# Issue of the value-spread DMAs moved from the sync queue to the scalar engine's stream in the transformer phase

A Trainium2 kernel in raw Bass, reviewed for correctness before it was run.

## The reference

~~~python
import numpy as np
import jax
import jax.numpy as jnp
def _softmax(x, axis=-1):
    return jax.nn.softmax(x, axis=axis)
def _gelu(x):
    return jax.nn.gelu(x, approximate=True)
def _silu(x):
    return jax.nn.silu(x)
def _sigmoid(x):
    return jax.nn.sigmoid(x)
def _layernorm(x, axis=-1, eps=1e-05):
    m = jnp.mean(x, axis=axis, keepdims=True)
    v = jnp.var(x, axis=axis, keepdims=True)
    return (x - m) / jnp.sqrt(v + eps)
def _scatter_add(tgt, idx, src, axis=0):
    return tgt.at[idx].add(src)
def _segment_sum(src, seg, n):
    return jax.ops.segment_sum(src, seg, n)
kernel_name = 'mk_recurrent_d1_jaxref_r8_9fa15f'
def setup_inputs(seed: int=0):
    np.random.seed(seed)
    _w = jnp.asarray
    def _L0_attn_setup():
        import jax, jax.numpy as jnp
        import numpy as np
        DM, EXP, N, K, FRAC = (128, 2, 16, 4, 16)
        D = DM * EXP
        DTR = D // FRAC
        EPS = 1e-06
        def _mamba_block(x, rms_w, in_W, in_b, conv_w, conv_b, A_log, dbc_W, dbc_b, dup_W, dup_b, out_W, out_b):
            residual = x
            h = x * jax.lax.rsqrt(jnp.mean(x * x, axis=-1, keepdims=True) + EPS) * rms_w
            proj = h @ in_W + in_b
            x1, g = (proj[..., :D], proj[..., D:])
            xt = jnp.transpose(x1, (0, 2, 1))
            xc = jax.lax.conv_general_dilated(xt, conv_w[:, None, :], window_strides=(1,), padding=[(K - 1, 0)], feature_group_count=D, dimension_numbers=('NCH', 'OIH', 'NCH'))
            xc = xc + conv_b[:, None]
            x1 = jax.nn.silu(jnp.transpose(xc, (0, 2, 1)))
            A = -jnp.exp(A_log)
            dbc = x1 @ dbc_W + dbc_b
            delta, Bm, Cm = (dbc[..., :DTR], dbc[..., DTR:DTR + N], dbc[..., DTR + N:])
            delta = jax.nn.softplus(delta @ dup_W + dup_b)
            A_disc = jnp.exp(delta[..., None] * A)
            B_x = delta[..., None] * Bm[:, :, None, :] * x1[..., None]
            Ad_t = jnp.transpose(A_disc, (1, 0, 2, 3))
            Bx_t = jnp.transpose(B_x, (1, 0, 2, 3))
            def step(hc, inp):
                a, b = inp
                hc = a * hc + b
                return (hc, hc)
            h0 = jnp.zeros((x.shape[0], D, N), x1.dtype)
            _, hs = jax.lax.scan(step, h0, (Ad_t, Bx_t))
            y = jnp.einsum('tbdn,btn->btd', hs, Cm)
            y = jax.nn.silu(g) * y
            out = y @ out_W + out_b
            return out + residual
        key = jax.random.key(seed)
        ks = jax.random.split(key, 12)
        s = lambda fan: 1.0 / np.sqrt(fan)
        x = jax.random.normal(ks[0], (2, 128, DM), jnp.float32)
        rms_w = jnp.ones((DM,), jnp.float32)
        in_W = jax.random.normal(ks[1], (DM, 2 * D), jnp.float32) * s(DM)
        in_b = jax.random.normal(ks[2], (2 * D,), jnp.float32) * s(DM)
        conv_w = jax.random.normal(ks[3], (D, K), jnp.float32) * s(K)
        conv_b = jax.random.normal(ks[4], (D,), jnp.float32) * s(K)
        A_log = jnp.log(jnp.tile(jnp.arange(1, N + 1, dtype=jnp.float32), (D, 1)))
        dbc_W = jax.random.normal(ks[5], (D, DTR + 2 * N), jnp.float32) * s(D)
        dbc_b = jax.random.normal(ks[6], (DTR + 2 * N,), jnp.float32) * s(D)
        dup_W = jax.random.normal(ks[7], (DTR, D), jnp.float32) * s(DTR)
        dup_b = jax.random.normal(ks[8], (D,), jnp.float32) * s(DTR)
        out_W = jax.random.normal(ks[9], (D, DM), jnp.float32) * s(D)
        out_b = jax.random.normal(ks[10], (DM,), jnp.float32) * s(D)
        return dict(x=x, rms_w=rms_w, in_W=in_W, in_b=in_b, conv_w=conv_w, conv_b=conv_b, A_log=A_log, dbc_W=dbc_W, dbc_b=dbc_b, dup_W=dup_W, dup_b=dup_b, out_W=out_W, out_b=out_b)
    _L0_attn_in = _L0_attn_setup()
    def _L0_ffn_setup():
        import jax, jax.numpy as jnp
        import numpy as np
        DIM = 128
        DEPTH = 6
        HEADS = 16
        DIM_HEAD = 64
        WINDOW = 32
        INNER = HEADS * DIM_HEAD
        DIM_INNER = int(DIM * 4 * 2 / 3)
        QK_SCALE = 8.0
        def shift_tokens(t):
            a, s = jnp.split(t, 2, -1)
            s = jnp.pad(s, ((0, 0), (1, 0), (0, 0)))[:, :-1]
            return jnp.concatenate([a, s], -1)
        def l2norm(t):
            return t / jnp.maximum(jnp.linalg.norm(t, axis=-1, keepdims=True), 1e-12)
        def rotate_half(x):
            x1, x2 = jnp.split(x, 2, -1)
            return jnp.concatenate([-x2, x1], -1)
        def rotary_tables(n):
            half = jnp.arange(0, DIM_HEAD, 2, dtype=jnp.float32)
            inv_freq = 1.0 / 10000.0 ** (half / DIM_HEAD)
            t = jnp.arange(n, dtype=jnp.float32)
            freqs = t[:, None] * inv_freq[None, :]
            freqs = jnp.concatenate([freqs, freqs], -1)
            base_scale = (half + 0.4 * DIM_HEAD) / (1.4 * DIM_HEAD)
            power = (t - n // 2) / (WINDOW // 2)
            scale = base_scale[None, :] ** power[:, None]
            scale = jnp.concatenate([scale, scale], -1)
            return (freqs, scale)
        def local_attention(q, k, v):
            b, h, n, d = q.shape
            w = WINDOW
            nw = n // w
            bq = q.reshape(b, h, nw, w, d)
            bk = k.reshape(b, h, nw, w, d)
            bv = v.reshape(b, h, nw, w, d)
            def look(t):
                p = jnp.pad(t, ((0, 0), (0, 0), (1, 0), (0, 0), (0, 0)))
                return jnp.concatenate([p[:, :, :nw], p[:, :, 1:]], axis=3)
            bk2, bv2 = (look(bk), look(bv))
            seq = jnp.arange(n).reshape(nw, w)
            seq_p = jnp.pad(seq, ((1, 0), (0, 0)), constant_values=-1)
            jt = jnp.concatenate([seq_p[:nw], seq_p[1:]], axis=1)
            it = seq[:, :, None]
            jb = jt[:, None, :]
            mask = (it < jb) | (it > jb + w) | (jb == -1)
            sim = jnp.einsum('bhwie,bhwje->bhwij', bq, bk2) * QK_SCALE
            sim = jnp.where(mask, -jnp.finfo(sim.dtype).max, sim)
            attn = jax.nn.softmax(sim, -1)
            out = jnp.einsum('bhwij,bhwje->bhwie', attn, bv2)
            return out.reshape(b, h, n, d)
        def attn_layer(x, Wqkv, qs, ksc, Wo):
            b, n, _ = x.shape
            qkv = x @ Wqkv
            q, k, v = jnp.split(qkv, 3, -1)
            sh = lambda t: t.reshape(b, n, HEADS, DIM_HEAD).transpose(0, 2, 1, 3)
            q, k, v = (sh(q), sh(k), sh(v))
            q = l2norm(q) * qs
            k = l2norm(k) * ksc
            freqs, scale = rotary_tables(n)
            cos, sin = (jnp.cos(freqs), jnp.sin(freqs))
            q = q * cos * scale + rotate_half(q) * sin * scale
            inv = 1.0 / scale
            k = k * cos * inv + rotate_half(k) * sin * inv
            out = local_attention(q, k, v)
            out = out.transpose(0, 2, 1, 3).reshape(b, n, INNER)
            return out @ Wo
        def ffn_layer(x, g, bln, W1, b1, W2, b2):
            mu = x.mean(-1, keepdims=True)
            var = ((x - mu) ** 2).mean(-1, keepdims=True)
            xn = (x - mu) / jnp.sqrt(var + 1e-05) * g + bln
            hg = xn @ W1 + b1
            a, gate = jnp.split(hg, 2, -1)
            return a * jax.nn.gelu(gate, approximate=False) @ W2 + b2
        key = jax.random.key(seed)
        ks = jax.random.split(key, 8)
        B, N = (2, 256)
        init = lambda k, shape: jax.random.normal(k, shape, jnp.float32) * 0.02
        return {'x': jax.random.normal(ks[0], (B, N, DIM), jnp.float32), 'Wqkv': init(ks[1], (DEPTH, DIM, 3 * INNER)), 'q_scale': jnp.ones((DEPTH, DIM_HEAD), jnp.float32), 'k_scale': jnp.ones((DEPTH, DIM_HEAD), jnp.float32), 'Wo': init(ks[2], (DEPTH, INNER, DIM)), 'ln_g': jnp.ones((DEPTH, DIM), jnp.float32), 'ln_b': jnp.zeros((DEPTH, DIM), jnp.float32), 'W1': init(ks[3], (DEPTH, DIM, 2 * DIM_INNER)), 'b1': jnp.zeros((DEPTH, 2 * DIM_INNER), jnp.float32), 'W2': init(ks[4], (DEPTH, DIM_INNER, DIM)), 'b2': jnp.zeros((DEPTH, DIM), jnp.float32)}
    _L0_ffn_in = _L0_ffn_setup()
    _d = {'L0_attn_x': _L0_attn_in['x'], 'L0_attn_rms_w': _L0_attn_in['rms_w'], 'L0_attn_in_W': _L0_attn_in['in_W'], 'L0_attn_in_b': _L0_attn_in['in_b'], 'L0_attn_conv_w': _L0_attn_in['conv_w'], 'L0_attn_conv_b': _L0_attn_in['conv_b'], 'L0_attn_A_log': _L0_attn_in['A_log'], 'L0_attn_dbc_W': _L0_attn_in['dbc_W'], 'L0_attn_dbc_b': _L0_attn_in['dbc_b'], 'L0_attn_dup_W': _L0_attn_in['dup_W'], 'L0_attn_dup_b': _L0_attn_in['dup_b'], 'L0_attn_out_W': _L0_attn_in['out_W'], 'L0_attn_out_b': _L0_attn_in['out_b'], 'L0_ffn_Wqkv': _L0_ffn_in['Wqkv'], 'L0_ffn_q_scale': _L0_ffn_in['q_scale'], 'L0_ffn_k_scale': _L0_ffn_in['k_scale'], 'L0_ffn_Wo': _L0_ffn_in['Wo'], 'L0_ffn_ln_g': _L0_ffn_in['ln_g'], 'L0_ffn_ln_b': _L0_ffn_in['ln_b'], 'L0_ffn_W1': _L0_ffn_in['W1'], 'L0_ffn_b1': _L0_ffn_in['b1'], 'L0_ffn_W2': _L0_ffn_in['W2'], 'L0_ffn_b2': _L0_ffn_in['b2']}
    _x0 = _d['L0_attn_x']
    _d['L0_attn_x'] = jax.random.normal(jax.random.fold_in(jax.random.key(seed), 1), (8, 256, 128), dtype=_x0.dtype)
    del _x0
    return _d
def reference(L0_attn_x, L0_attn_rms_w, L0_attn_in_W, L0_attn_in_b, L0_attn_conv_w, L0_attn_conv_b, L0_attn_A_log, L0_attn_dbc_W, L0_attn_dbc_b, L0_attn_dup_W, L0_attn_dup_b, L0_attn_out_W, L0_attn_out_b, L0_ffn_Wqkv, L0_ffn_q_scale, L0_ffn_k_scale, L0_ffn_Wo, L0_ffn_ln_g, L0_ffn_ln_b, L0_ffn_W1, L0_ffn_b1, L0_ffn_W2, L0_ffn_b2):
    def _L0_attn_ref(x, rms_w, in_W, in_b, conv_w, conv_b, A_log, dbc_W, dbc_b, dup_W, dup_b, out_W, out_b):
        import jax, jax.numpy as jnp
        import numpy as np
        DM, EXP, N, K, FRAC = (128, 2, 16, 4, 16)
        D = DM * EXP
        DTR = D // FRAC
        EPS = 1e-06
        def _mamba_block(x, rms_w, in_W, in_b, conv_w, conv_b, A_log, dbc_W, dbc_b, dup_W, dup_b, out_W, out_b):
            residual = x
            h = x * jax.lax.rsqrt(jnp.mean(x * x, axis=-1, keepdims=True) + EPS) * rms_w
            proj = h @ in_W + in_b
            x1, g = (proj[..., :D], proj[..., D:])
            xt = jnp.transpose(x1, (0, 2, 1))
            xc = jax.lax.conv_general_dilated(xt, conv_w[:, None, :], window_strides=(1,), padding=[(K - 1, 0)], feature_group_count=D, dimension_numbers=('NCH', 'OIH', 'NCH'))
            xc = xc + conv_b[:, None]
            x1 = jax.nn.silu(jnp.transpose(xc, (0, 2, 1)))
            A = -jnp.exp(A_log)
            dbc = x1 @ dbc_W + dbc_b
            delta, Bm, Cm = (dbc[..., :DTR], dbc[..., DTR:DTR + N], dbc[..., DTR + N:])
            delta = jax.nn.softplus(delta @ dup_W + dup_b)
            A_disc = jnp.exp(delta[..., None] * A)
            B_x = delta[..., None] * Bm[:, :, None, :] * x1[..., None]
            Ad_t = jnp.transpose(A_disc, (1, 0, 2, 3))
            Bx_t = jnp.transpose(B_x, (1, 0, 2, 3))
            def step(hc, inp):
                a, b = inp
                hc = a * hc + b
                return (hc, hc)
            h0 = jnp.zeros((x.shape[0], D, N), x1.dtype)
            _, hs = jax.lax.scan(step, h0, (Ad_t, Bx_t))
            y = jnp.einsum('tbdn,btn->btd', hs, Cm)
            y = jax.nn.silu(g) * y
            out = y @ out_W + out_b
            return out + residual
        return _mamba_block(x, rms_w, in_W, in_b, conv_w, conv_b, A_log, dbc_W, dbc_b, dup_W, dup_b, out_W, out_b)
    def _L0_ffn_ref(x, Wqkv, q_scale, k_scale, Wo, ln_g, ln_b, W1, b1, W2, b2):
        import jax, jax.numpy as jnp
        import numpy as np
        DIM = 128
        DEPTH = 6
        HEADS = 16
        DIM_HEAD = 64
        WINDOW = 32
        INNER = HEADS * DIM_HEAD
        DIM_INNER = int(DIM * 4 * 2 / 3)
        QK_SCALE = 8.0
        def shift_tokens(t):
            a, s = jnp.split(t, 2, -1)
            s = jnp.pad(s, ((0, 0), (1, 0), (0, 0)))[:, :-1]
            return jnp.concatenate([a, s], -1)
        def l2norm(t):
            return t / jnp.maximum(jnp.linalg.norm(t, axis=-1, keepdims=True), 1e-12)
        def rotate_half(x):
            x1, x2 = jnp.split(x, 2, -1)
            return jnp.concatenate([-x2, x1], -1)
        def rotary_tables(n):
            half = jnp.arange(0, DIM_HEAD, 2, dtype=jnp.float32)
            inv_freq = 1.0 / 10000.0 ** (half / DIM_HEAD)
            t = jnp.arange(n, dtype=jnp.float32)
            freqs = t[:, None] * inv_freq[None, :]
            freqs = jnp.concatenate([freqs, freqs], -1)
            base_scale = (half + 0.4 * DIM_HEAD) / (1.4 * DIM_HEAD)
            power = (t - n // 2) / (WINDOW // 2)
            scale = base_scale[None, :] ** power[:, None]
            scale = jnp.concatenate([scale, scale], -1)
            return (freqs, scale)
        def local_attention(q, k, v):
            b, h, n, d = q.shape
            w = WINDOW
            nw = n // w
            bq = q.reshape(b, h, nw, w, d)
            bk = k.reshape(b, h, nw, w, d)
            bv = v.reshape(b, h, nw, w, d)
            def look(t):
                p = jnp.pad(t, ((0, 0), (0, 0), (1, 0), (0, 0), (0, 0)))
                return jnp.concatenate([p[:, :, :nw], p[:, :, 1:]], axis=3)
            bk2, bv2 = (look(bk), look(bv))
            seq = jnp.arange(n).reshape(nw, w)
            seq_p = jnp.pad(seq, ((1, 0), (0, 0)), constant_values=-1)
            jt = jnp.concatenate([seq_p[:nw], seq_p[1:]], axis=1)
            it = seq[:, :, None]
            jb = jt[:, None, :]
            mask = (it < jb) | (it > jb + w) | (jb == -1)
            sim = jnp.einsum('bhwie,bhwje->bhwij', bq, bk2) * QK_SCALE
            sim = jnp.where(mask, -jnp.finfo(sim.dtype).max, sim)
            attn = jax.nn.softmax(sim, -1)
            out = jnp.einsum('bhwij,bhwje->bhwie', attn, bv2)
            return out.reshape(b, h, n, d)
        def attn_layer(x, Wqkv, qs, ksc, Wo):
            b, n, _ = x.shape
            qkv = x @ Wqkv
            q, k, v = jnp.split(qkv, 3, -1)
            sh = lambda t: t.reshape(b, n, HEADS, DIM_HEAD).transpose(0, 2, 1, 3)
            q, k, v = (sh(q), sh(k), sh(v))
            q = l2norm(q) * qs
            k = l2norm(k) * ksc
            freqs, scale = rotary_tables(n)
            cos, sin = (jnp.cos(freqs), jnp.sin(freqs))
            q = q * cos * scale + rotate_half(q) * sin * scale
            inv = 1.0 / scale
            k = k * cos * inv + rotate_half(k) * sin * inv
            out = local_attention(q, k, v)
            out = out.transpose(0, 2, 1, 3).reshape(b, n, INNER)
            return out @ Wo
        def ffn_layer(x, g, bln, W1, b1, W2, b2):
            mu = x.mean(-1, keepdims=True)
            var = ((x - mu) ** 2).mean(-1, keepdims=True)
            xn = (x - mu) / jnp.sqrt(var + 1e-05) * g + bln
            hg = xn @ W1 + b1
            a, gate = jnp.split(hg, 2, -1)
            return a * jax.nn.gelu(gate, approximate=False) @ W2 + b2
        for i in range(DEPTH):
            x = attn_layer(shift_tokens(x), Wqkv[i], q_scale[i], k_scale[i], Wo[i]) + x
            x = ffn_layer(shift_tokens(x), ln_g[i], ln_b[i], W1[i], b1[i], W2[i], b2[i]) + x
        return x
    x = L0_attn_x
    xn = _layernorm(x, axis=-1)
    s = _L0_attn_ref(xn, L0_attn_rms_w, L0_attn_in_W, L0_attn_in_b, L0_attn_conv_w, L0_attn_conv_b, L0_attn_A_log, L0_attn_dbc_W, L0_attn_dbc_b, L0_attn_dup_W, L0_attn_dup_b, L0_attn_out_W, L0_attn_out_b)
    g = _silu(_L0_ffn_ref(xn, L0_ffn_Wqkv, L0_ffn_q_scale, L0_ffn_k_scale, L0_ffn_Wo, L0_ffn_ln_g, L0_ffn_ln_b, L0_ffn_W1, L0_ffn_b1, L0_ffn_W2, L0_ffn_b2))
    x = x + s * g
    return x
_drawn_inputs = setup_inputs
def setup_inputs(seed=0):
    import zlib
    import numpy as np
    out = dict(_drawn_inputs(seed))
    spreads = {'L0_attn_rms_w': (1.0, 0.2),
     'L0_ffn_q_scale': (1.0, 0.6),
     'L0_ffn_k_scale': (1.0, 0.6),
     'L0_ffn_ln_g': (1.0, 0.6),
     'L0_ffn_ln_b': (0.0, 0.8),
     'L0_ffn_b1': (0.0, 0.8),
     'L0_ffn_b2': (0.0, 0.1)}
    factors = {'L0_ffn_W1': 4.065, 'L0_ffn_W2': 4.029}
    for name, (base, spread) in spreads.items():
        noise = np.random.default_rng([zlib.crc32(name.encode()), seed]).standard_normal(out[name].shape)
        drawn = base * np.exp(spread * noise) if base else spread * noise
        out[name] = jnp.asarray(drawn.astype(out[name].dtype))
    for name, factor in factors.items():
        out[name] = (out[name] * factor).astype(out[name].dtype)
    return out
~~~

## The kernel before

This version passed the check below.

Parts that the change does not touch are left out, as marked.

~~~python
from contextlib import ExitStack
import numpy as np
import concourse.bass as bass
from concourse import mybir
ALU = mybir.AluOpType
ACT = mybir.ActivationFunctionType
AX_X = mybir.AxisListType.X
F32 = mybir.dt.float32
BF16 = mybir.dt.bfloat16
F32R = mybir.dt.float32r
P = 128
LN_EXP = "natural_log_exp_and_others"
NB, SEQ, DM = 8, 256, 128
TILES = SEQ // P
DEPTH, HEADS, DH, WIN = 6, 16, 64, 32
INNER = HEADS * DH
GROUPS, GH = 4, 4
FFI = int(DM * 4 * 2 / 3)
FFC = [(0, 128), (128, 128), (256, FFI - 256)]
STEPS = DEPTH * NB
DI, NST, KC, DTR = 256, 16, 4, 16
DBLK = DI // P
NP_ = 4
PIECES = NST // NP_
QK_SCALE = 8.0
MASKED = -1e37
VH = DH + 1
MVEC = 10 + DBLK * (KC + NST)
NVEC = 9
T_USES = ["OT3p", "TR00", "TR01", "TR10", "TR11", "PT0", "TR20", "TR21", "PT1", "OT0", "TR30", "TR31", "PT2", "OT1",
          "PT3", "OT2"]
TPOS = {name: n for n, name in enumerate(T_USES)}
V_IN = 7 * 16
class Memory:
    def __init__(self, nc, ctx):
        self.nc, self.ctx = nc, ctx
    def sb(self, name, shape, dt=F32):
        return self.ctx.enter_context(self.nc.sbuf_tensor(name, shape, dt))
    def sem(self, name):
        return self.ctx.enter_context(self.nc.semaphore(name))
def mamba_phase(nc, t, banks, ident, XT, ST):
    NI = NB * TILES
    with ExitStack() as ctx:
# ... lines 44 to 66 left out
        XN = m.sb("XN", [P, NI, DM])
        HN = m.sb("HN", [P, NI, DM])
        HT = m.sb("HT", [P, NB, SEQ])
# ... lines 70 to 103 left out
        PJ, PC = 8, 7
# ... lines 105 to 110 left out
        SMALL_IN = 16 * len(loads)
        block = ctx.enter_context(nc.Block())
        @block.sync
        def _(sp):
            sp.dma_start(xin[:], t["x"].rearrange("b (i p) n -> p (b i) n", p=P)).then_inc(x_in, 16)
            for dst, src in loads:
                sp.dma_start(dst, src).then_inc(small_in, 16)
        @block.gpsimd
        def _(pool):
# ... lines 120 to 130 left out
        def pe_batch(pe, b, first, last):
# ... lines 132 to 134 left out
            for c in range(DBLK):
                if c == 1 and not first:
                    pe.wait_ge(out_added, b)
                    bk = proj[1]
                else:
                    bk = done(2 if c == 0 else 1, c)
                pe.matmul(bk[:, 0:SEQ], inW[:, (DBLK + c) * P:(DBLK + c + 1) * P], HT[:, b, :], start=True, stop=True)\
                  .then_inc(proj_full, 1)
# ... lines 143 to 162 left out
            for k in range(PIECES + 1):
# ... lines 164 to 170 left out
                if k > 0:
# ... lines 172 to 178 left out
                    mm.then_inc(y_full, 1)
            bk = done(6 if last else 8, 1)
            pe.wait_ge(yg_done, DBLK * b + DBLK)
            for c in range(DBLK):
# ... lines 183 to 185 left out
        def _(pe):
            pe.wait_ge(small_in, SMALL_IN)
            for n in range(8):
                pe.wait_ge(norm_done, n // 4 + 1)
                if n >= 2:
                    pe.wait_ge(tp_copied, n - 1)
                src = XN if n < 4 else HN
                for j in range(4):
                    mm = pe.transpose(proj[n % 2][:, j * P:(j + 1) * P], src[:, 4 * (n % 4) + j, :], ident[:])
                mm.then_inc(tp_full, 1)
            pe.wait_ge(tp_copied, 8)
# ... lines 197 to 201 left out
        def act_x1(act, b, first):
            for c in range(DBLK):
                act.wait_ge(proj_full, c + 1 if first else b * PJ + c)
                if not first:
                    act.wait_ge(conv_done, DBLK * b)
# ... lines 207 to 254 left out
        def _(act):
# ... lines 256 to 263 left out
            for n in range(8):
                act.wait_ge(tp_full, n + 1)
                src = proj[n % 2][:].rearrange("p (b t) -> p b t", t=SEQ)
                i = n % 4
                if n < 4:
                    act.activation(XT[0:DH, 2 * i:2 * i + 2, 0:SEQ], src[0:DH], ACT.Copy)
                    act.activation(XT[DH:, 2 * i:2 * i + 2, 1:], src[DH:], ACT.Copy).then_inc(tp_copied, 1)
                else:
                    act.activation(HT[:, 2 * i:2 * i + 2, :], src, ACT.Identity, scale=rmsw).then_inc(tp_copied, 1)
            act_x1(act, 0, True)
            act_conv(act, 0)
# ... lines 275 to 278 left out
        LINKS = (KC - 1) * DBLK + 4 * DBLK + 1 + DBLK + PIECES * DBLK
        def dve_conv(dve, b, first, link):
            for c in range(DBLK):
# ... lines 282 to 286 left out
                for k in range(1, KC):
                    ins = dve.scalar_tensor_tensor(cv[:, c, :], x1p[:, c, k:k + SEQ], cvw[:, c, k:k + 1],
                                                   cv[:, c, :], ALU.mult, ALU.add)
                    if k < KC - 1:
                        link(ins)
                    else:
                        ins.then_inc(conv_done, 1)
        def dve_silu(dve, b, c, src, e, dst, e_done, done, link):
            dve.wait_ge(e_done, DBLK * b + c + 1)
            link(dve.tensor_scalar(den[:, c, :], e[:, c, :], 1.0, None, ALU.add))
            link(dve.reciprocal(den[:, c, :], den[:, c, :]))
            dve.tensor_tensor(dst[:, c, :], src[:, c, :], den[:, c, :], ALU.mult).then_inc(done, 1)
        def dve_batch(dve, b, first, last, before):
            count = [before]
# ... lines 301 to 356 left out
            if not last:
                dve_silu(dve, b + 1, 1, cv, ce, x1s, cexp_done, x1_done, link)
            dve.wait_ge(proj_full, b * PJ + (8 if last else 10))
            for h in range(2):
                r = slice(h * DH, (h + 1) * DH)
# ... lines 362 to 412 left out
def transformer_phase(nc, t, R, T, C0, SB, OB, ident, XT):
    with ExitStack() as ctx:
        m = Memory(nc, ctx)
        S = {name: m.sem(name) for name in (
            "qk_full", "v_full", "t_full", "s_full", "o_full", "c_full",
            "sq_done", "v_copied", "t_copied", "ex_done", "sqx_done", "yv_done", "ge_done", "yq_done",
            "mul_done", "ss_done", "ssc_done", "rinv_done", "sb_done", "no_done",
            "ra_done", "xc_done", "xn_done", "gate_done", "rf_done",
            "rs_done", "nm_done", "rt_done", "v_in0", "v_in1", "dve_link", "act_link")}
        identb = m.sb("identb", [P, P], BF16)
        maskb = m.sb("maskb", [P, 2 * TILES * 2 * WIN], BF16)
        rot = m.sb("rot", [P, 2, TILES, 2, DH])
        mean = m.sb("mean", [P, P])
# ... lines 426 to 435 left out
        XV = m.sb("XV", [P, NB, TILES, P])
        AB = m.sb("AB", [P, 2, 8, 512])
        ssq = m.sb("ssq", [P, 64])
        ssc = m.sb("ssc", [P, 64])
        lnq = m.sb("lnq", [P, 64])
        yq = m.sb("yq", [P, 64])
        yq2 = m.sb("yq2", [P, 64])
        tq = m.sb("tq", [P, 64])
        rinv = m.sb("rinv", [P, 64])
        qkT = m.sb("qkT", [P, 2, 4, WIN + SEQ])
        V = m.sb("V", [P, 2, 4, HEADS, VH])
        mx = m.sb("mx", [P, 8])
        Pb = m.sb("Pb", [P, 2, 8, 2 * WIN])
        PT = m.sb("PT", [P, 2, GH, P])
        rden = m.sb("rden", [P, TILES, GH])
        On = m.sb("On", [P, 2, TILES, GH * DH])
        OT = m.sb("OT", [P, 2 * GROUPS, 2, SEQ])
        xc = m.sb("xc", [P, 2, SEQ])
        sqx = m.sb("sqx", [P, 2, SEQ])
        yv = m.sb("yv", [P, 2, SEQ])
        yv2 = sqx
        ge = m.sb("ge", [P, 3, 512])
        ebias = m.sb("ebias", [P, 1])
        eps = m.sb("eps", [P, 1])
        xv_in = m.sem("xv_in")
        const_in, wqkv_in = m.sem("const_in"), m.sem("wqkv_in")
        wo_in, w1_in, w2_in = m.sem("wo_in"), m.sem("w1_in"), m.sem("w2_in")
        pool_set, mask_set = m.sem("pool_set"), m.sem("mask_set")
        POOL_SET = 8
        loads = [(yv[:, 0, :], t["c_mask"]), (rot[:], t["c_rot"]),
                 (vecs[:], t["layer_vecs"]),
                 (qks[:, :, 0, :], t["q_scale"].partition_broadcast(P)),
                 (qks[:, :, 1, :], t["k_scale"].partition_broadcast(P))]
        CONST_IN = 16 * len(loads)
        def pair_even(i):
            return (i - 2) // 2 if 2 <= i <= STEPS and i % 2 == 0 else None
        def pair_odd(i):
            return (i - 3) // 2 if 3 <= i <= STEPS + 1 and i % 2 == 1 else None
        def xpair(p):
            b = 2 * (p % (NB // 2))
            return XT[:, b:b + 2, 0:SEQ]
        def xhalf(p, h):
            b = 2 * (p % (NB // 2))
            return XT[h * DH:(h + 1) * DH, b:b + 2, h:h + SEQ]
        block = ctx.enter_context(nc.Block())
        @block.sync
        def _(sp):
            def load_qkv(l):
                w = t["Wqkv"][l]
                dst = wqkv[:, l % 2, 0:2 * INNER].rearrange("p (g c n) -> p g c n", g=GROUPS, c=2)
                for c in range(2):
                    sp.dma_start(dst[:, :, c, :], w[:, c * INNER:(c + 1) * INNER]
                                 .rearrange("p (g n) -> p g n", g=GROUPS)).then_inc(wqkv_in, 16)
                sp.dma_start(wqkv[:, l % 2, 2 * INNER:], w[:, 2 * INNER:]).then_inc(wqkv_in, 16)
            def load_wo(l):
                sp.dma_start(wo[:], t["Wo"][l].rearrange("(c p) n -> p c n", p=P)).then_inc(wo_in, 16)
            def load_w1(l):
                sp.dma_start(w1[:], t["W1"][l]).then_inc(w1_in, 16)
            def load_w2(l):
                sp.dma_start(w2[:, 0:2, :], t["W2"][l][0:2 * P, :].rearrange("(c p) n -> p c n", p=P))\
                  .then_inc(w2_in, 16)
                sp.dma_start(w2[0:FFI - 2 * P, 2, :], t["W2"][l][2 * P:FFI, :]).then_inc(w2_in, 16)
            def spread_v(s):
                v_in = S[f"v_in{s % 2}"]
                a = V[:, s % 2]
                sp.wait_ge(S["v_copied"], 4 * s + 2)
                for dst, q, src in ((0, 1, 0), (2, 0, 1), (0, 3, 2), (2, 2, 3)):
                    sp.dma_start(a[q * WIN:(q + 1) * WIN, dst], a[src * WIN:(src + 1) * WIN, 1]).then_inc(v_in, 16)
                sp.wait_ge(S["v_copied"], 4 * s + 4)
                for dst, q, src in ((2, 1, 0), (0, 2, 1), (2, 3, 2)):
                    sp.dma_start(a[q * WIN:(q + 1) * WIN, dst], a[src * WIN:(src + 1) * WIN, 3]).then_inc(v_in, 16)
            def arrange_x(q):
                for h in range(TILES):
                    for b in (2 * q, 2 * q + 1):
                        sp.dma_start(XV[:, b % NB, h, :].rearrange("p (t r) -> p t r", t=TILES),
                                     XT[:, b % NB, 0:SEQ].rearrange("p (t h r) -> p t h r", t=TILES, h=2)[:, :, h, :])\
                          .then_inc(xv_in, 16)
            load_qkv(0)
            for q in range(NB // 2):
                arrange_x(q)
            for dst, src in loads:
                sp.dma_start(dst, src).then_inc(const_in, 16)
            load_wo(0)
            load_w1(0)
            load_w2(0)
            sp.wait_ge(wqkv_in, 48)
            load_qkv(1)
            sp.wait_ge(pool_set, POOL_SET)
            for i in range(-1, STEPS + 2):
                l = i // NB
                p = (i - 4) // 2
                if i >= 4 and i % 2 == 0 and 2 * p + NB < STEPS:
                    sp.wait_ge(S["rf_done"], 2 * p + 2)
                    arrange_x(p + NB // 2)
                if 0 <= i + 1 < STEPS:
                    spread_v(i + 1)
                if i >= NB and i % NB == 1 and l < DEPTH:
                    sp.wait_ge(S["c_full"], 10 * pair_even(i - 1) + 1)
                    sp.wait_ge(wo_in, 16 * l)
                    load_wo(l)
                    sp.wait_ge(wqkv_in, 48 * l + 48)
                    if l + 1 < DEPTH:
                        load_qkv(l + 1)
                if i >= NB and i % NB == 2 and l < DEPTH:
                    sp.wait_ge(S["c_full"], 10 * pair_odd(i - 1) + 10)
                    sp.wait_ge(w1_in, 16 * l)
                    sp.wait_ge(w2_in, 32 * l)
                    load_w1(l)
                    load_w2(l)
        def pe_iter(pe, i):
            s = i + 1
            nxt, att = 0 <= s < STEPS, 0 <= i < STEPS
            pe_, po = pair_even(i), pair_odd(i)
            layer = s // NB
            def qk(u):
                n = 8 * s + u
                if u == 0:
                    pe.wait_ge(wqkv_in, 48 * layer + 48)
                    if layer > 0:
                        pe.wait_ge(S["rf_done"], 2 * ((s - NB) // 2 + 1))
                if u < 2:
                    if s > 0:
                        pe.wait_ge(S["v_copied"], 4 * s - 1 + u)
                else:
                    pe.wait_ge(S["mul_done"], n - 1)
                pe.matmul(R[u % 2][:], XT[:, s % NB, (u % 2) * P:(u % 2 + 1) * P],
                          wqkv[:, layer % 2, (u // 2) * 512:(u // 2 + 1) * 512], start=True, stop=True)\
                  .then_inc(S["qk_full"], 1)
            def v(n):
                if n < 2:
                    pe.wait_ge(S["mul_done"], 8 * s + 7 + n)
                else:
                    pe.wait_ge(S["v_copied"], 4 * s + n - 1)
                hf = n % 2
                if n == 0:
                    pe.wait_ge(xv_in, 64 * (s // 2 + 1))
                pe.matmul(R[n % 2][:], XV[:, s % NB, n // 2, :], wqkv[:, layer % 2, 2 * INNER + hf * 512:2 * INNER + (hf + 1) * 512],
                          start=True, stop=True).then_inc(S["v_full"], 1)
            def t_use(ev):
                n = 16 * i + TPOS[ev]
                if n > 1:
                    pe.wait_ge(S["t_copied"], n - 1)
            def tr(g, tl):
                t_use(f"TR{g}{tl}")
                pe.wait_ge(S["nm_done"], 8 * i + 2 * g + tl + 1)
                for c in range(4):
                    mm = pe.transpose(T[:, c * P:(c + 1) * P], AB[:, i % 2, 2 * g + tl, c * P:(c + 1) * P], ident[:])
                mm.then_inc(S["t_full"], 1)
            def scores(g):
                pe.wait_ge(S["t_copied"], 16 * i + TPOS[f"TR{g}1"])
                if 4 * i + g > 0:
                    pe.wait_ge(S["sb_done"], 4 * i + g)
                for odd in range(2):
                    pe.matmul(SB[:, odd, 0:SEQ], identb[:], maskb[:], start=True, stop=False, skip_group_check=True)
                for c in range(2):
                    for tl in range(TILES):
                        for w in range(4):
                            tok, col = tl * P + w * WIN, (TILES * c + tl) * 2 * WIN
                            for odd in range(2):
                                p0 = DH * odd
                                mm = pe.matmul(SB[w * WIN:(w + 1) * WIN, odd, col:col + 2 * WIN],
                                               qkT[p0:p0 + DH, g % 2, c, WIN + tok:2 * WIN + tok],
                                               qkT[p0:p0 + DH, g % 2, 2 + c, tok:tok + 2 * WIN],
                                               start=False, stop=True, skip_group_check=True)
                mm.then_inc(S["s_full"], 1)
# ... lines 601 to 607 left out
            def ov(g):
# ... lines 609 to 611 left out
                if g == 0:
                    pe.wait_ge(S[f"v_in{i % 2}"], V_IN * (i // 2 + 1))
                for k in range(GH):
                    hl = 2 * (k % 2) + k // 2
                    for w in range(4):
                        for tl in range(TILES):
                            mm = pe.matmul(OB[w * WIN:(w + 1) * WIN, tl, hl * VH:(hl + 1) * VH],
                                           PT[2 * WIN * tl:2 * WIN * (tl + 1), g % 2, k, w * WIN:(w + 1) * WIN],
                                           V[2 * WIN * tl:2 * WIN * (tl + 1), i % 2, w, GH * g + hl, :],
                                           start=True, stop=True, skip_group_check=True)
                mm.then_inc(S["o_full"], 1)
            def ot(ev):
                step = i - 1 if ev == "OT3p" else i
                g = int(ev[2])
                t_use(ev)
# ... lines 627 to 632 left out
            def w_out(g):
                if g == 0:
                    if pe_ > 0:
                        pe.wait_ge(S["rf_done"], 2 * pe_)
                    pe.wait_ge(wo_in, 16 * (2 * pe_ // NB) + 16)
                pe.wait_ge(S["t_copied"], 16 * i if g == 3 else 16 * (i - 1) + TPOS[f"OT{g}"])
                for k in (2 * g, 2 * g + 1):
                    mm = pe.matmul(C0[:], wo[:, k, :], OT[:, k].rearrange("p b t -> p (b t)"), start=k == 0, stop=k == 7)
# ... lines 641 to 645 left out
            def var_x():
                pe.wait_ge(S["sqx_done"], pe_ + 1)
                pe.matmul(C0[:], mean[:], sqx[:].rearrange("p b t -> p (b t)"), start=True, stop=True)\
                  .then_inc(S["c_full"], 1)
            def w_1(c, half):
                f0, n = FFC[c]
                if half:
                    if c == 0:
                        pe.wait_ge(S["xn_done"], po + 1)
                        pe.wait_ge(w1_in, 16 * (2 * po // NB) + 16)
                    else:
                        pe.wait_ge(S["ge_done"], 3 * po + c)
                elif c == 0:
                    pe.wait_ge(S["ge_done"], 3 * po + 3)
                else:
                    pe.wait_ge(S["gate_done"], 3 * po + c)
                pe.matmul(C0[0:n, :], w1[:, half * FFI + f0:half * FFI + f0 + n], xc[:].rearrange("p b t -> p (b t)"),
                          start=True, stop=True).then_inc(S["c_full"], 1)
            def w_2():
# ... lines 665 to 669 left out
            ev, od = pe_ is not None, po is not None
            if 1 <= i <= STEPS:
                ot("OT3p")
            if nxt:
# ... lines 674 to 737 left out
            if nxt:
                v(0)
            if ev:
                var_x()
            if od:
                w_1(2, 0)
            if att:
                ptr(3)
            if nxt:
                v(1)
            if att:
                ot("OT2")
                ov(3)
            if nxt:
                v(2)
            if od:
                w_2()
            if nxt:
                v(3)
        def act_iter(act, i, links):
            s = i + 1
            nxt, att = 0 <= s < STEPS, 0 <= i < STEPS
            pe_, po = pair_even(i), pair_odd(i)
            ev, od = pe_ is not None, po is not None
            def square_qk(u):
                n = 8 * s + u
                act.wait_ge(S["qk_full"], n + 1)
                if n >= 2:
                    act.wait_ge(S["ss_done"], n - 1)
                act.activation(sq[:, u % 2, :], R[u % 2][:], ACT.Square).then_inc(S["sq_done"], 1)
            def copy_tr(g, tl):
                act.wait_ge(S["t_full"], 16 * i + TPOS[f"TR{g}{tl}"])
                if 4 * i + g >= 2:
                    act.wait_ge(S["s_full"], 4 * i + g - 1)
                act.activation(qkT[:, g % 2, :, WIN + tl * P:WIN + (tl + 1) * P],
                               T.rearrange("p (c t) -> p c t", t=P), ACT.Copy).then_inc(S["t_copied"], 1)
            def exp_p(g):
                act.wait_ge(S["sb_done"], 4 * i + g + 1)
                act.activation(Pb[:, g % 2], Pb[:, g % 2], ACT.Exp, scale=QK_SCALE / 4.0).then_inc(S["ex_done"], 1)
            def copy_pt(g):
                act.wait_ge(S["t_full"], 16 * i + TPOS[f"PT{g}"])
                if 4 * i + g >= 2:
                    act.wait_ge(S["o_full"], 4 * i + g - 1)
                act.activation(PT[:, g % 2], T.rearrange("p (k j) -> p k j", j=P), ACT.Copy).then_inc(S["t_copied"], 1)
            def copy_ot(evn):
                step = i - 1 if evn == "OT3p" else i
                g = int(evn[2])
                act.wait_ge(S["t_full"], 16 * i + TPOS[evn])
                if step >= 2:
                    act.wait_ge(S["c_full"], 10 * (step // 2 - 1) + 1)
                act.activation(OT[:, 2 * g:2 * g + 2, step % 2, :], T.rearrange("p (c t) -> p c t", c=2), ACT.Copy)\
                   .then_inc(S["t_copied"], 1)
            def copy_v(n):
                act.wait_ge(S["v_full"], 4 * s + n + 1)
                if s >= 2:
                    act.wait_ge(S["o_full"], 4 * (s - 1))
                act.activation(V[:, s % 2, 1 + 2 * (n // 2), 8 * (n % 2):8 * (n % 2) + 8, 0:DH],
                               R[n % 2].rearrange("p (h d) -> p h d", h=8), ACT.Copy).then_inc(S["v_copied"], 1)
            def link(ins):
                links[0] += 1
                ins.then_inc(S["act_link"], 1)
                act.wait_ge(S["act_link"], links[0])
            def guess_q():
                act.wait_ge(S["ssc_done"], s + 1)
                link(act.activation(lnq[:], ssc[:], ACT.Ln, scale=2.0 ** 16))
                link(act.activation(yq[:], lnq[:], ACT.Exp, scale=-0.5, bias=ebias[:]))
                act.activation(yq2[:], yq[:], ACT.Square).then_inc(S["yq_done"], 1)
            def square_x():
                act.wait_ge(S["xc_done"], pe_ + 1)
                act.activation(sqx[:], xc[:], ACT.Square).then_inc(S["sqx_done"], 1)
            def guess_v():
                act.wait_ge(S["c_full"], 10 * pe_ + 3)
                link(act.activation(yv[:], C0.rearrange("p (b t) -> p b t", b=2), ACT.Ln, bias=eps[:]))
                link(act.activation(yv[:], yv[:], ACT.Exp, scale=-0.5))
                act.activation(yv2[:], yv[:], ACT.Square).then_inc(S["yv_done"], 1)
            def gelu(c):
                f0, n = FFC[c]
                act.wait_ge(S["c_full"], 10 * po + 4 + c)
                if po > 0:
                    act.wait_ge(S["c_full"], 10 * po)
                act.activation(ge[0:n, c, :], C0[0:n, :], ACT.Gelu, bias=vecs[0:n, 2 * po // NB, 6 + c:7 + c])\
                   .then_inc(S["ge_done"], 1)
            if 1 <= i <= STEPS:
                copy_ot("OT3p")
            if nxt:
                square_qk(0)
            if att:
                copy_tr(0, 0)
            if nxt:
                square_qk(1)
            if att:
                copy_tr(0, 1)
                copy_tr(1, 0)
            if nxt:
                square_qk(2)
            if att:
                exp_p(0)
                copy_tr(1, 1)
            if nxt:
                square_qk(3)
            if att:
                copy_pt(0)
                exp_p(1)
            if od:
                gelu(0)
            if att:
                copy_tr(2, 0)
            if nxt:
                square_qk(4)
            if od:
                gelu(1)
            if att:
                copy_tr(2, 1)
                copy_pt(1)
            if nxt:
                square_qk(5)
            if od:
                gelu(2)
                act.preload_act_table_set(LN_EXP)
            if att:
                copy_ot("OT0")
                exp_p(2)
                copy_tr(3, 0)
            if nxt:
                square_qk(6)
            if ev:
                square_x()
            if att:
                copy_tr(3, 1)
                copy_pt(2)
            if nxt:
                square_qk(7)
            if att:
                exp_p(3)
                copy_ot("OT1")
            if nxt:
                copy_v(0)
            if att:
                copy_pt(3)
            if nxt:
                guess_q()
            if ev:
                guess_v()
            if nxt:
                copy_v(1)
            if att:
                copy_ot("OT2")
            if nxt:
                copy_v(2)
                copy_v(3)
        def dve_iter(dve, i, links):
            s = i + 1
            nxt, att = 0 <= s < STEPS, 0 <= i < STEPS
            pe_, po = pair_even(i), pair_odd(i)
            ev, od = pe_ is not None, po is not None
            def unit(u):
                n = 8 * s + u
                if s % NB == 0 and u == 0:
                    dve.wait_ge(S["rt_done"], 2 * TILES * (s // NB + 1))
                dve.wait_ge(S["sq_done"], n + 1)
                if n >= 2:
                    dve.wait_ge(S["rs_done"], n - 1)
                tab = rt[:, (s // NB) % 2]
                dve.tensor_tensor(qc[:, u % 2, :], R[u % 2][:], tab[:, 0, u % 2, :], ALU.mult)
                dve.tensor_tensor(qn[:, u % 2, :].rearrange("p (h z d) -> p h z d", h=8, z=2)[:, :, ::-1, :],
                                  R[u % 2].rearrange("p (h z d) -> p h z d", h=8, z=2),
                                  tab[:, 1, u % 2, :].rearrange("p (h z d) -> p h z d", h=8, z=2), ALU.mult)\
                   .then_inc(S["mul_done"], 1)
                dve.reduce_sum(ssq[:, 8 * u:8 * u + 8], sq[:, u % 2, :].rearrange("p (h d) -> p h d", d=DH), AX_X)\
                   .then_inc(S["ss_done"], 1)
            def guard_q():
                dve.wait_ge(S["ss_done"], 8 * s + 8)
                if s > 0:
                    dve.wait_ge(S["yq_done"], s)
                dve.tensor_scalar(ssc[:], ssq[:], 1e-24, None, ALU.max).then_inc(S["ssc_done"], 1)
            def link(ins):
                links[0] += 1
                ins.then_inc(S["dve_link"], 1)
                dve.wait_ge(S["dve_link"], links[0])
            def norm_q():
                dve.wait_ge(S["yq_done"], s + 1)
                link(dve.tensor_tensor(tq[:], ssc[:], yq2[:], ALU.mult))
                if s > 0:
                    dve.wait_ge(S["nm_done"], 8 * s)
                dve.scalar_tensor_tensor(rinv[:], tq[:], 3.0, yq[:], ALU.subtract, ALU.mult).then_inc(S["rinv_done"], 1)
            def softmax(g):
                dve.wait_ge(S["s_full"], 4 * i + g + 1)
                src = SB[:, :, 0:SEQ].rearrange("p o (h j) -> p o h j", h=4)
                link(dve.reduce_max(mx[:].rearrange("p (o h) -> p o h", o=2), src, AX_X))
                if 4 * i + g >= 2:
                    dve.wait_ge(S["t_full"], 16 * i + TPOS[f"PT{g - 2}"] if g >= 2 else 16 * (i - 1) + TPOS[f"PT{g + 2}"])
                dve.tensor_tensor(Pb[:, g % 2].rearrange("p (o h) j -> p o h j", o=2), src,
                                  mx[:].rearrange("p (o h e) -> p o h e", o=2, e=1).broadcast_to([P, 2, 4, 2 * WIN]),
                                  ALU.subtract).then_inc(S["sb_done"], 1)
            def norm_o(step, g):
                dve.wait_ge(S["o_full"], 4 * step + g + 1)
                o = OB[:, :, 0:GH * VH].rearrange("p t (h d) -> p t h d", h=GH)
                link(dve.reciprocal(rden[:], o[:, :, :, DH]))
                if g >= 2:
                    dve.wait_ge(S["t_full"], 16 * step + TPOS[f"OT{g - 2}"])
                elif step > 0:
                    dve.wait_ge(S["t_full"], 16 * (step - 1) + TPOS["OT2"] if g == 0 else 16 * step + TPOS["OT3p"])
                dve.tensor_tensor(On[:, g % 2].rearrange("p t (h d) -> p t h d", h=GH),
                                  o[:, :, :, 0:DH],
                                  rden[:].rearrange("p t (h e) -> p t h e", e=1).broadcast_to([P, TILES, GH, DH]), ALU.mult)\
                   .then_inc(S["no_done"], 1)
            def res_attention():
                dve.wait_ge(S["c_full"], 10 * pe_ + 1)
                for h in range(2):
                    dve.tensor_tensor(xhalf(pe_, h), C0[h * DH:(h + 1) * DH].rearrange("p (b t) -> p b t", b=2),
                                      xhalf(pe_, h), ALU.add).then_inc(S["ra_done"], 1)
            def center():
                dve.wait_ge(S["c_full"], 10 * pe_ + 2)
# ... lines 951 to 966 left out
            def res_ff(p):
                dve.wait_ge(S["c_full"], 10 * p + 10)
                for h in range(2):
                    r = slice(h * DH, (h + 1) * DH)
                    dve.scalar_tensor_tensor(xhalf(p, h), C0[r].rearrange("p (b t) -> p b t", b=2),
                                             vecs[r, 2 * p // NB, 2:3], xhalf(p, h), ALU.add, ALU.add)\
                       .then_inc(S["rf_done"], 1)
            if 1 <= i <= STEPS:
                norm_o(i - 1, 3)
            if i >= 4 and i % 2 == 0:
# ... lines 977 to 1018 left out
        def pool_iter(pool, i):
            s = i + 1
            nxt, att = 0 <= s < STEPS, 0 <= i < STEPS
            def tables(l):
                if l >= 2:
# ... lines 1024 to 1062 left out
        def _(pool):
# ... lines 1064 to 1066 left out
            for g in range(2):
                pool.memset(qkT[:, g, :, 0:WIN], 0.0).then_inc(pool_set, 1)
                pool.memset(V[:, g, :, :, DH:], 1.0).then_inc(pool_set, 1)
            pool.wait_ge(pool_set, POOL_SET - 1)
            pool.memset(V[0:WIN, :, 0, :, 0:DH], 0.0).then_inc(pool_set, 1)
            pool.wait_ge(pool_set, POOL_SET)
            pool.wait_ge(const_in, CONST_IN)
            for i in range(-1, STEPS + 2):
                pool_iter(pool, i)
        @block.tensor
        def _(pe):
            pe.wait_ge(const_in, CONST_IN)
            pe.wait_ge(pool_set, POOL_SET)
            pe.wait_ge(mask_set, 2)
            for i in range(-1, STEPS + 2):
                pe_iter(pe, i)
        @block.scalar
        def _(act):
# ... lines 1085 to 1087 left out
            act.wait_ge(pool_set, POOL_SET)
            for i in range(-1, STEPS + 2):
                act_iter(act, i, links)
        @block.vector
        def _(dve):
# ... lines 1093 to 1095 left out
            dve.tensor_copy(identb[:], ident[:]).then_inc(mask_set, 1)
            for i in range(-1, STEPS + 3):
                dve_iter(dve, i, links)
def gate_phase(nc, t, banks, ident, XT, ST):
    with ExitStack() as ctx:
        m = Memory(nc, ctx)
        CH = NB // 2
# ... lines 1103 to 1151 left out
        def _(sp):
            dst = t["out"].rearrange("b (i p) n -> p (b i) n", p=P)
            src = t["x"].rearrange("b (i p) n -> p (b i) n", p=P)
            for h in range(2):
                sp.dma_start(xin[:, 8 * h:8 * h + 8, :], src[:, 8 * h:8 * h + 8, :]).then_inc(x_in, 16)
            for c in range(CH):
                sp.wait_ge(o_done, c + 1)
                if c >= 1:
                    sp.wait_ge(stored, 16 * c)
                sp.dma_start(dst[:, 4 * c:4 * c + 4, :], out[:, c % 2]).then_inc(stored, 16)
            sp.wait_ge(stored, 16 * CH)
def kernel_body(nc, t):
    with ExitStack() as ctx:
        m = Memory(nc, ctx)
        ident = m.sb("ident", [P, P])
        XT = m.sb("XT", [P, NB, SEQ + 1])
        ST = m.sb("ST", [P, NB, SEQ])
        single = [ctx.enter_context(nc.psum_tensor(f"bank{i}", [P, 512], F32)) for i in range(4)]
        scores = ctx.enter_context(nc.psum_tensor("bank45", [P, 2, 512], F32))
        values = ctx.enter_context(nc.psum_tensor("bank67", [P, 2, 512], F32))
# ... lines 1172 to 1176 left out
def constants():
    f = np.float32
    n = SEQ
    half = np.arange(0, DH, 2, dtype=f)
    inv_freq = (f(1.0) / np.power(f(10000.0), half / f(DH))).astype(f)
    tok = np.arange(n, dtype=f)
    fr = (tok[:, None] * inv_freq[None, :]).astype(f)
    fr = np.concatenate([fr, fr], -1)
    base_scale = (half + f(0.4 * DH)) / f(1.4 * DH)
    power = (tok - f(n // 2)) / f(WIN // 2)
    scale = np.power(base_scale[None, :], power[:, None]).astype(f)
    scale = np.concatenate([scale, scale], -1)
# ... lines 1189 to 1191 left out
    for c, sc in enumerate((scale, (f(1.0) / scale).astype(f))):
        for z, tr in enumerate((cos, sin)):
            tab[:, z, :, c, :] = (tr * sc).astype(f).reshape(TILES, P, DH).transpose(1, 0, 2)
    mask = np.zeros((P, GH // 2, TILES, 2 * WIN), f)
    i, j = np.arange(P)[:, None] % WIN, np.arange(2 * WIN)[None, :]
    bad = (j < i) | (j > i + WIN)
    mask[:] = np.where(bad, f(MASKED), f(0))[:, None, None, :]
    mask[0:WIN, :, 0, 0:WIN] = MASKED
    K = DTR + 2 * NST
    sel = np.zeros((K, 2 * NST, P), f)
# ... lines 1202 to 1204 left out
_INS = {"x": "L0_attn_x", "rms_w": "L0_attn_rms_w", "in_W": "L0_attn_in_W", "in_b": "L0_attn_in_b",
# ... lines 1206 to 1222 left out
PACKED = ("in_b", "conv_b", "dup_b", "out_b", "rms_w", "conv_w", "A_log", "ln_g", "ln_b", "b2", "b1")
def kernel(**inputs):
# ... lines 1225 to 1232 left out
    for short, a in {**laid, **constants()}.items():
        a = np.ascontiguousarray(a)
        arrays[f"in_{short}"] = a
        t[short] = nc.dram_tensor(f"in_{short}", a.shape, mybir.dt.from_np(a.dtype), kind="ExternalInput").ap()
    t["out"] = nc.dram_tensor("out_0", given["x"].shape, F32, kind="ExternalOutput").ap()
# ... lines 1238 to 1241 left out
~~~

## The change

After each step's value projection is copied into `V`, seven small SBUF-to-SBUF DMAs replicate 32-partition blocks into the slots that the windowed attention reads. These DMAs used to be issued by the sync engine, between the weight reloads and the `arrange_x` transfers. The change issues them from the scalar engine, directly after the copies that produce their source. They then no longer queue behind weight traffic, and in its loop the sync engine is left with only `arrange_x` and weight loads.

~~~diff
--- before.py
+++ after.py
@@ -494,17 +494,8 @@
             def load_w2(l):
                 sp.dma_start(w2[:, 0:2, :], t["W2"][l][0:2 * P, :].rearrange("(c p) n -> p c n", p=P))\
                   .then_inc(w2_in, 16)
                 sp.dma_start(w2[0:FFI - 2 * P, 2, :], t["W2"][l][2 * P:FFI, :]).then_inc(w2_in, 16)
-            def spread_v(s):
-                v_in = S[f"v_in{s % 2}"]
-                a = V[:, s % 2]
-                sp.wait_ge(S["v_copied"], 4 * s + 2)
-                for dst, q, src in ((0, 1, 0), (2, 0, 1), (0, 3, 2), (2, 2, 3)):
-                    sp.dma_start(a[q * WIN:(q + 1) * WIN, dst], a[src * WIN:(src + 1) * WIN, 1]).then_inc(v_in, 16)
-                sp.wait_ge(S["v_copied"], 4 * s + 4)
-                for dst, q, src in ((2, 1, 0), (0, 2, 1), (2, 3, 2)):
-                    sp.dma_start(a[q * WIN:(q + 1) * WIN, dst], a[src * WIN:(src + 1) * WIN, 3]).then_inc(v_in, 16)
             def arrange_x(q):
                 for h in range(TILES):
                     for b in (2 * q, 2 * q + 1):
                         sp.dma_start(XV[:, b % NB, h, :].rearrange("p (t r) -> p t r", t=TILES),
@@ -526,10 +517,8 @@
                 p = (i - 4) // 2
                 if i >= 4 and i % 2 == 0 and 2 * p + NB < STEPS:
                     sp.wait_ge(S["rf_done"], 2 * p + 2)
                     arrange_x(p + NB // 2)
-                if 0 <= i + 1 < STEPS:
-                    spread_v(i + 1)
                 if i >= NB and i % NB == 1 and l < DEPTH:
                     sp.wait_ge(S["c_full"], 10 * pair_even(i - 1) + 1)
                     sp.wait_ge(wo_in, 16 * l)
                     load_wo(l)
@@ -796,8 +785,16 @@
             def link(ins):
                 links[0] += 1
                 ins.then_inc(S["act_link"], 1)
                 act.wait_ge(S["act_link"], links[0])
+            def spread_v(half):
+                v_in = S[f"v_in{s % 2}"]
+                a = V[:, s % 2]
+                act.wait_ge(S["v_copied"], 4 * s + 2 * half + 2)
+                moves = ((2, 1, 0), (0, 2, 1), (2, 3, 2)) if half else ((0, 1, 0), (2, 0, 1), (0, 3, 2), (2, 2, 3))
+                for dst, q, src in moves:
+                    act.dma_start(a[q * WIN:(q + 1) * WIN, dst], a[src * WIN:(src + 1) * WIN, 1 + 2 * half])\
+                       .then_inc(v_in, 16)
             def guess_q():
                 act.wait_ge(S["ssc_done"], s + 1)
                 link(act.activation(lnq[:], ssc[:], ACT.Ln, scale=2.0 ** 16))
                 link(act.activation(yq[:], lnq[:], ACT.Exp, scale=-0.5, bias=ebias[:]))
@@ -882,10 +879,12 @@
                 copy_v(1)
             if att:
                 copy_ot("OT2")
             if nxt:
+                spread_v(0)
                 copy_v(2)
                 copy_v(3)
+                spread_v(1)
         def dve_iter(dve, i, links):
             s = i + 1
             nxt, att = 0 <= s < STEPS, 0 <= i < STEPS
             pe_, po = pair_even(i), pair_odd(i)
~~~

## The check

The check is the build for the chip, then a run in the instruction-level simulator with its race detector on. The run must end, and the outputs must be finite and agree with the reference within bounds. The ways it can end:

A. it passes
B. a data race: two accesses to the same memory (SBUF, PSUM or DRAM) that nothing orders, a PSUM bank conflict among them
C. a semaphore race: a wait that different increments can meet, or an increment or clear that is not ordered with a wait and can change what the wait sees
D. deadlock or hang: instructions wait on each other for ever, whether the build finds the cycle, the simulator stops, or the run times out
E. NaN or inf turns up in an output or on the way
F. wrong values: finite, but they differ from the reference by more than the check allows
G. a read of memory that was never written or still holds another tile's data, or an access out of bounds
H. the build refuses the kernel: no space, an operand or instruction that the hardware rules do not allow, or a check of the builder such as low-precision accumulation
I. the chip stops the program with an error

## The review, before the run

**Same transfers.** With `half=0` the source slot is `1 + 2 * half` = 1 and the four `(dst, q, src)` triples match the old ones. With `half=1` the slot is 3 and the other three match. The guard `nxt` is `0 <= s < STEPS`, which equals the old `0 <= i + 1 < STEPS`. `s`, `V`, `S` and `WIN` are all in scope in `act_iter`.

**Read after write on `V`.** `copy_v(0)` and `copy_v(1)` fill heads 0-7 and 8-15 of slot 1. `copy_v(2)` and `copy_v(3)` do the same for slot 3. Program order on ScalarE alone would not make that data visible to a DMA. The code therefore waits on completion: `act.wait_ge(S["v_copied"], 4 * s + 2 * half + 2)` gives 4s+2 and 4s+4. Only ScalarE increments `v_copied`, four times per step, so those values mean exactly copies 0-1 and 0-3. The ones column comes from Pool, and ScalarE waits `pool_set` before its loop.

**Deadlock.** ScalarE waits on its own earlier copies, which sit ahead of the wait in its stream. PE's `v(2)` needs `v_copied` 4s+1 and `v(3)` needs 4s+2. Neither needs the spread, so no cycle appears. `ov(0)` of step s needs `v_in`, which ScalarE issues at the end of iteration s-1. Of PE's work, that iteration depends only on what is issued up to `v(3)` of iteration s-1.

**Write after read on `V`.** The DMAs of step s overwrite slots 0 and 2 of parity s%2, last read by `ov` of step s-2. `copy_v` waits `o_full` at 4(s-1), which covers steps 0 to s-2, and it precedes the DMAs in the same stream. `copy_v` of step s+2 rewrites slots 1 and 3 after `o_full` 4(s+1). PE reached that only after its `v_in` wait for step s, so the earlier DMAs have finished reading.

**Overlap inside a step.** First-half destinations are (slot 0; quadrants 1, 3) and (slot 2; quadrants 0, 2). Second-half destinations are (slot 2; quadrants 1, 3) and (slot 0; quadrant 2). They are disjoint, and none is the zeroed slot 0, quadrant 0. `copy_v(2)` and `copy_v(3)` write slot 3 while the first half reads slot 1.

**Semaphore `v_in`.** Seven DMAs of 16 give 112 = `V_IN` per step, and parity is kept in two semaphores. PE waits `V_IN * (i // 2 + 1)`, the full total for that parity. Step s+2 cannot add to it before step s has been consumed. Only ScalarE's queue now increments it.

**What SP lost.** This is the place that deserves the least trust, because the old `v_copied` waits also throttled SP. Each remaining SP transfer has its own guard.
- `arrange_x(p + 4)` waits `rf_done` 2p+2. `res_ff(p)` follows `c_full` 10p+10, and PE issued that after `v` of steps 2p and 2p+1, the last readers of those `XV` batches.
- At i=8l+1 the wait is `c_full` 10(4l-1)+1, the last `w_out` of layer l-1. It frees `wo`. The `wqkv` half being refilled was last read at step 8l-1, in PE iteration 8l-2.
- At i=8l+2 the wait is `c_full` 10(4l-1)+10, the last `w_2`, which frees `w1` and `w2`.
- `xv_in` could already have more than one `arrange_x` outstanding (four at the start). The old spread never waited on `xv_in`, so this is unchanged.

**Legality.** The Trainium skill's "DMA: Bandwidth & Descriptors" allows plain copies from the ACT queue. Each move is fp32 to fp32, 32 partitions by 4160 contiguous bytes, with partitions in dim 0. No PSUM is touched.

**End of phase.** PE waits for every spread through step 47, so no ScalarE DMA is in flight when the block closes. Arithmetic is unchanged.

Chances: A 94%, B 2%, C 1%, D 1%, E 0.3%, F 0.5%, G 0.4%, H 0.6%, I 0.2%.

Forecast: A

## The result

The version failed with a semaphore race.

~~~text
SemaphoreRace: PE (I-7415) waits for semaphore $163 xv_in >= 320, which can be met by SP (I-1633) (incremented it to 272), SP (I-1634) (incremented it to 288), SP (I-1635) (incremented it to 304), SP (I-1636) (incremented it to 320) and also by SP (I-1638) (incremented it to 336), SP (I-1639) (incremented it to 352), SP (I-1640) (incremented it to 368), SP (I-1641) (incremented it to 384): on hardware the wait may pass after either.
~~~

## The repair

A later version passed the same check. Against the failing version:

~~~diff
--- before.py
+++ after.py
@@ -511,18 +511,19 @@
             load_w2(0)
             sp.wait_ge(wqkv_in, 48)
             load_qkv(1)
             sp.wait_ge(pool_set, POOL_SET)
             for i in range(-1, STEPS + 2):
                 l = i // NB
                 p = (i - 4) // 2
                 if i >= 4 and i % 2 == 0 and 2 * p + NB < STEPS:
                     sp.wait_ge(S["rf_done"], 2 * p + 2)
+                    sp.wait_ge(xv_in, 64 * (p + NB // 2))
                     arrange_x(p + NB // 2)
                 if i >= NB and i % NB == 1 and l < DEPTH:
                     sp.wait_ge(S["c_full"], 10 * pair_even(i - 1) + 1)
                     sp.wait_ge(wo_in, 16 * l)
                     load_wo(l)
                     sp.wait_ge(wqkv_in, 48 * l + 48)
                     if l + 1 < DEPTH:
                         load_qkv(l + 1)
                 if i >= NB and i % NB == 2 and l < DEPTH:
~~~

## Why

**The increments.** Each `arrange_x` call issues four DMAs on SP, each with `.then_inc(xv_in, 16)`, so one call adds 64. The four calls before the loop bring `xv_in` to 256. The call at i=4 (p=0, q=4) takes it through 272, 288, 304 and 320. The call at i=6 (p=1, q=5) takes it through 336 to 384. These are the two groups of SP instructions in the message.

**The wait.** PE runs `pe.wait_ge(xv_in, 64 * (s // 2 + 1))` in `v(0)`. The value 320 arises for s=8 and s=9, in PE iterations 7 and 8. The message does not say which of the two I-7415 is.

**What guards the sixth call.** The only guard is `sp.wait_ge(S["rf_done"], 2 * p + 2)`, which is 4. That needs `res_ff(1)`, hence `c_full` 20, hence `w_2` for pair 1, which PE issues in iteration 5. So SP may issue the sixth call two PE iterations before the wait for 320. Nothing on that path says the fifth call has completed. When PE waits, `xv_in` may be fed by both calls, and 320 need not mean that all 64 increments of the fifth call are in.

**Why the change exposed it.** The old SP waits on `v_copied` did not order the two calls. The last before the sixth call was `spread_v(6)` at 4*6+4 = 28, and step 6 had waited only for `xv_in` 256. What did order them was the position of the spread DMAs:
- `spread_v(5)` was queued on SP right after the fifth `arrange_x`, in trip i=4.
- `ov(0)` in PE iteration 5 waits for its seven DMAs at 112 * (5 // 2 + 1) = 336.
- PE then issues `w_2`, which leads through `rf_done` 4 to the sixth call.

If a later DMA on SP's queue completes only after earlier ones, the fifth call was done before the sixth started. With the spreads on ScalarE's queue, their completion no longer shows that SP's earlier transfers are done. SP then has no later DMA between the two calls whose completion anyone awaits.

The startup calls fit the same account. Four are outstanding together, but `pe.wait_ge(const_in, CONST_IN)` waits for loads queued behind them on SP, and no race is reported on the waits for 64 to 256.

**The repair.** The one added line, `sp.wait_ge(xv_in, 64 * (p + NB // 2))`, makes SP wait for everything issued so far before it adds more: 256 before the fifth call, 320 before the sixth. At each such wait the target equals the full total issued, so only complete landing can meet it. PE's 320 can then no longer be reached with the sixth call's help. This is a cure, because it inserts the missing order before every call that the loop issues. It cannot deadlock, since SP waits only for its own DMAs already issued. The moved `spread_v`, its `v_copied` waits and the `v_in` totals stay as the failing version has them; the fault lay in the order that SP lost when the spreads left its queue.

**Not settled.** The checker's rule about queue order is not printed. That it accepted the earlier version through the spread DMAs is inferred from the two versions and the startup case.

## On a chip

It could do harm: PE's `v(0)` could pass its wait and read old data in `XV`, giving wrong values without an error. This rests on the Trainium skill's "DMA: Bandwidth & Descriptors", which reports that a wait on a semaphore shared by two DMAs in flight was met on trn2 by the later DMA's early engine completions before the earlier one had fully landed. How often it would happen here is not shown; the `w_2` that leads to the sixth call comes two PE iterations after the one that leads to the fifth. The same page says that completion is not FIFO per issuing engine, so the queue order that the earlier version seems to have passed on should not be relied on in general either.

## The review in hindsight

The review looked at the right place, naming what SP lost as least trusted, and then closed it wrongly: "`xv_in` could already have more than one `arrange_x` outstanding (four at the start). The old spread never waited on `xv_in`, so this is unchanged." It assumed that order could come only from a wait SP executes. It did not ask what the completion of the spread DMAs, awaited by PE, had implied about earlier DMAs on the same queue.

It also rested on "Each remaining SP transfer has its own guard". For `arrange_x`, the `rf_done` guard protects the bytes of `XV` from being overwritten early. It does not show that the previous call's `xv_in` count is complete.

The printed code was enough to see the ambiguity. Listing the increments that may be in flight when PE waits for 320 gives the fifth call up to 320 and the sixth up to 384, with `rf_done` 4 reachable from PE iteration 5. The startup case was no precedent, because there `pe.wait_ge(const_in, CONST_IN)` first waits for loads queued later on SP.

The review checked `v_in` for exactly this ambiguity and left `xv_in` without the same count.

## What to carry to other kernels

When DMAs move from one issuing engine to another, check the semaphores of the DMAs that stay behind. A transfer that someone awaited may have been the only thing that let the checker order earlier transfers on its queue; on a chip its completion need not prove that they had finished. For each counted DMA semaphore, list the increments that can be in flight at each wait; if a later batch's increments can help to meet a wait for the earlier batch's count, waiting for that count before issuing the later batch, or using one semaphore per batch in flight, is a cure. A guard against overwriting data does not by itself make the count unambiguous.
